# Narrow attention, MLP and two wide attention layers over latent rows

A Trainium2 kernel in raw Bass, and a series of changes to it. Each change is traced through the code, then its result is given.

The kernel runs a narrow attention, an MLP and two wide attention layers over 512 latent rows held in SBUF as `keep["x"]`, inside `Phase`s that each end in an all-engine barrier. In `wide_attentions`, TensorE fills a ring of four PSUM banks in the order of `job_of`. ScalarE writes the high part of most jobs and raises `ring.hi_done`; VectorE subtracts it to get the low part and frees the bank. SP streams the weights of 16 head pairs into two `stage` buffers, and GpSimd splits them into `w` and `wo`, except for pair 0's `w`, which ScalarE and VectorE split themselves. Counting semaphores written out by hand order everything.

## The inputs

The reference program's inputs, by name, type and shape:

~~~text
x: float32 [2, 256, 256]
ctx_2048: float32 [2, 512, 256]
mask_BxS2_ik0: int32 [2, 512]
mask_BxS2_bf1: bool [2, 512]
L0_xattn_q_w: float32 [256, 256]
L0_xattn_q_b: float32 [256]
L0_xattn_kv_w: float32 [256, 512]
L0_xattn_kv_b: float32 [512]
L0_xattn_out_w: float32 [256, 256]
L0_xattn_out_b: float32 [256]
L0_xattn_postnorm_w: float32 [256]
L0_xattn_mlp_w1: float32 [256, 1024]
L0_xattn_mlp_b1: float32 [1024]
L0_xattn_mlp_w2: float32 [1024, 256]
L0_xattn_mlp_b2: float32 [256]
L1_xattn_ln1_scale: float32 [256]
L1_xattn_ln1_offset: float32 [256]
L1_xattn_wq1: float32 [256, 2048]
L1_xattn_bq1: float32 [2048]
L1_xattn_wk1: float32 [256, 2048]
L1_xattn_bk1: float32 [2048]
L1_xattn_wv1: float32 [256, 2048]
L1_xattn_bv1: float32 [2048]
L1_xattn_wo1: float32 [2048, 256]
L1_xattn_bo1: float32 [256]
L1_xattn_bias_k1: float32 [1, 1, 16, 128]
L1_xattn_bias_v1: float32 [1, 1, 16, 128]
L1_xattn_ln2_scale: float32 [256]
L1_xattn_ln2_offset: float32 [256]
L1_xattn_wq2: float32 [256, 2048]
L1_xattn_bq2: float32 [2048]
L1_xattn_wk2: float32 [256, 2048]
L1_xattn_bk2: float32 [2048]
L1_xattn_wv2: float32 [256, 2048]
L1_xattn_bv2: float32 [2048]
L1_xattn_wo2: float32 [2048, 256]
L1_xattn_bo2: float32 [256]
L1_xattn_bias_k2: float32 [1, 1, 16, 128]
L1_xattn_bias_v2: float32 [1, 1, 16, 128]
L1_xattn_ln_mlp_scale: float32 [256]
L1_xattn_ln_mlp_offset: float32 [256]
L1_xattn_w_fc1: float32 [256, 1024]
L1_xattn_b_fc1: float32 [1024]
L1_xattn_w_fc2: float32 [1024, 256]
L1_xattn_b_fc2: float32 [256]
L2_xattn_Wq: float32 [256, 256]
L2_xattn_Wk: float32 [256, 256]
L2_xattn_Wv: float32 [256, 256]
L2_xattn_Wo: float32 [256, 256]
L2_xattn_ln_gamma: float32 [256]
L2_xattn_ln_beta: float32 [256]
L2_xattn_gate: float32 [1]
L3_xattn_ln1_w: float32 [256]
L3_xattn_ln1_b: float32 [256]
L3_xattn_q_w: float32 [256, 256]
L3_xattn_q_b: float32 [256]
L3_xattn_k_w: float32 [256, 256]
L3_xattn_k_b: float32 [256]
L3_xattn_v_w: float32 [256, 256]
L3_xattn_v_b: float32 [256]
L3_xattn_cproj_w: float32 [256, 256]
L3_xattn_cproj_b: float32 [256]
L3_xattn_ln2_w: float32 [256]
L3_xattn_ln2_b: float32 [256]
L3_xattn_fc_w: float32 [256, 1024]
L3_xattn_fc_b: float32 [1024]
L3_xattn_proj_w: float32 [1024, 256]
L3_xattn_proj_b: float32 [256]
~~~

## The kernel

This version passes the check below. Parts that the changes do not touch are left out, as marked.

~~~python
from contextlib import ExitStack
import numpy as np
from concourse import mybir
F32 = mybir.dt.float32
F32R = mybir.dt.float32r
I32 = mybir.dt.int32
U8 = mybir.dt.uint8
ALU = mybir.AluOpType
ACT = mybir.ActivationFunctionType
AX = mybir.AxisListType
P = 128
B = 2
Q = 256
S = 512
D = 256
KT = D // P
ROWS = B * Q
RT = ROWS // P
CT = B * S // P
H = 16
DN = D // H
DW = 128
F = 1024
FT = F // P
PAIRS = H // 2
MASKED = -float(2 ** 100)
def padded(h):
    return 32 * (h // 4) + h % 4
def raw(ap):
    return ap.bitcast(F32)
class Ring:
    def __init__(self, banks, sem, name):
        self.banks = banks
        self.n = len(banks)
        self.full = sem(f"{name}_full")
        self.hi_done = sem(f"{name}_hi_done")
        self.free = [sem(f"{name}_free{i}") for i in range(self.n)]
    def bank(self, job):
        return self.banks[job % self.n]
    def wait_bank(self, pe, job):
        if job >= self.n:
            pe.wait_ge(self.free[job % self.n], job // self.n)
    def wait_evacuated(self, engine, job):
        engine.wait_ge(self.free[job % self.n], job // self.n + 1)
    def freed_by(self, job):
        return self.free[job % self.n]
def product3(nc, out, lhs, rhs, start, stop, loose=False):
    (lh, ll), (rh, rl) = lhs, rhs
    nc.tensor.matmul(out, lh, rh, start=start, stop=False, skip_group_check=loose)
    nc.tensor.matmul(out, lh, rl, start=False, stop=False, skip_group_check=loose)
    return nc.tensor.matmul(out, ll, rh, start=False, stop=stop, skip_group_check=loose)
def both(pair, index):
    return tuple(t[index] for t in pair)
def load_table(nc, keep, function):
    nc.scalar.activation(keep["nowhere"][:, :], keep["ident"][:, 0:1], function)
class Chain:
    def __init__(self, engine, done):
        self.engine, self.done, self.count = engine, done, 0
    def __call__(self, instruction):
        self.count += 1
        instruction.then_inc(self.done, 1)
        self.engine.wait_ge(self.done, self.count)
# ... lines 63 to 76 left out
class Phase:
    def __init__(self, nc, name):
        self.nc, self.name, self.ctx, self.sems = nc, name, ExitStack(), []
    def __enter__(self):
        self.ctx.__enter__()
        return self
    def __exit__(self, *error):
        self.ctx.__exit__(*error)
        if self.sems and not error[0]:
            self.nc.clear_and_free_semaphores(self.sems)
            self.nc.all_engine_barrier()
    def sb(self, name, shape, dt=F32):
        return self.ctx.enter_context(self.nc.sbuf_tensor(f"{self.name}_{name}", shape, dt))
    def hilo(self, name, shape):
        return self.sb(name + "_hi", shape, F32R), self.sb(name + "_lo", shape, F32R)
    def psum(self, n):
        return [self.ctx.enter_context(self.nc.psum_tensor(f"{self.name}_bank{i}", [P, 512], F32)) for i in range(n)]
    def sem(self, name):
        self.sems.append(self.nc.alloc_semaphore(f"{self.name}_{name}"))
        return self.sems[-1]
    def ring(self, banks):
        return Ring(banks, self.sem, "ring")
    def block(self):
        return self.ctx.enter_context(self.nc.Block())
def transpose_context(nc, io, keep):
    with Phase(nc, "prep") as ph:
# ... lines 103 to 109 left out
        def _(sp):
            sp.dma_start(ctx_rows[:, :, :], io["ctx_2048"].rearrange("b (t p) d -> p (b t) d", p=P)).then_inc(loaded, 16)
            sp.dma_start(keep["x"][:, :, :], io["x"].rearrange("b (t p) d -> p (b t) d", p=P)).then_inc(loaded, 16)
        @block.gpsimd
        def _(pool):
            nc.gpsimd.memset(keep["ident"][:, :], 0.0).then_inc(cleared, 1)
            pool.wait_ge(cleared, 1)
            nc.gpsimd.affine_select(out=keep["ident"][:, :], in_=keep["ident"][:, :], compare_op=ALU.not_equal, fill=1.0,
                                    base=0, pattern=[[-1, P]], channel_multiplier=1).then_inc(ident_ready, 1)
# ... lines 119 to 129 left out
        def _(act):
            for job, (to, _, kt, t0) in enumerate(jobs):
                act.wait_ge(ring.full, job + 1)
                nc.scalar.copy(to[0][:, kt, t0 * P:t0 * P + 512], ring.bank(job)[:, :]).then_inc(ring.hi_done, 1)
        @block.vector
        def _(dve):
            for job, (to, _, kt, t0) in enumerate(jobs):
                dve.wait_ge(ring.hi_done, job + 1)
                nc.vector.tensor_tensor(to[1][:, kt, t0 * P:t0 * P + 512], ring.bank(job)[:, :],
                                        raw(to[0][:, kt, t0 * P:t0 * P + 512]), ALU.subtract).then_inc(ring.freed_by(job), 1)
def narrow_attention(nc, io, keep, cfg):
# ... lines 141 to 145 left out
    OCTETS = B * KT
    with Phase(nc, name) as ph:
# ... lines 148 to 164 left out
        TSLOTS = 5
# ... lines 166 to 172 left out
            def wide_wo(at):
                return wide_parts[wide_at[at][0]][:, wide_at[at][1], :]
# ... lines 175 to 184 left out
        scores = ph.ctx.enter_context(nc.psum_tensor(f"{name}_scores", [P, score_slots, slot_width], F32))
        ring = ph.ring(banks)
        q_dram = nc.dram_tensor(f"{name}_q_dram", [OCTETS, 8, DN, 3, Q], F32).ap()
        k_dram = nc.dram_tensor(f"{name}_k_dram", [OCTETS, 8, DN, 3, nk], F32).ap()
        Q_PARTS, K_PARTS = (0, 1, 0), (0, 0, 1)
        mask_dram = nc.dram_tensor(f"{name}_mask_dram", [1, B, nk], F32).ap()
# ... lines 191 to 200 left out
        WEIGHTS = (1, 0, 2, 3, 4)
# ... lines 202 to 213 left out
        HEADS = units * 4
        def key_source(part, kt, b, c0, n):
            src, per = (sources[0], S) if c0 < S else (sources[1], extra)
            at = b * per + (c0 if c0 < S else c0 - S)
            return src[part][:, kt, at:at + n]
        LAG = 3 if nk == S else 2
        def product_before(t):
            return t // 4 - 1 if t % 4 == 1 and t >= 4 else None
        BIAS_UNIT = 2
# ... lines 223 to 230 left out
        def slot_scores(m):
            return scores[:, m % score_slots, 0:nk]
# ... lines 233 to 237 left out
        def _(sp):
            for i in WEIGHTS:
# ... lines 240 to 246 left out
                if i == WEIGHTS[2]:
                    sp.dma_start(gate[:, :], io[cfg["gate"]].partition_broadcast(P)).then_inc(small_loaded, 16)
                    sp.dma_start(out_bias[:, :], io[cfg["out_bias"]].partition_broadcast(P)).then_inc(small_loaded, 16)
            if cfg["bias_values"]:
                for i in range(2):
# ... lines 252 to 298 left out
        @block.gpsimd
        def _(pool):
            if parts and not parts.plain:
                parts.root(nc, pool)
                pool.wait_ge(parts.rstd_ready, 1)
            if extra:
                nc.gpsimd.memset(raw(mask_row[:, :, S:nk]), 0.0).then_inc(padding_set, 1)
            pool.wait_ge(mask_ready, 1)
            for r in range(2):
                if r:
# ... lines 309 to 312 left out
                nc.gpsimd.memset(raw(q_stack[r][:, :, :, :]), 0.0).then_inc(zeroed, 1)
                pool.wait_ge(zeroed, r + 1)
                for a in range(2):
                    nc.gpsimd.memset(raw(q_stack[r][64 * a + 32:64 * a + 64, a, :, :]), 1.0).then_inc(cleared[r], 1)
                pool.wait_ge(cleared[r], 2)
                if r:
                    pool.wait_ge(ring.full, u0)
                nc.gpsimd.memset(raw(k_stack[r][:, :, :]), 0.0).then_inc(cleared[r], 1)
            for m in range(2 * HEADS):
                slot, small = m % probs_slots, m % small_slots
                pool.wait_ge(inverse_done, m // 2 + 1)
                nc.gpsimd.tensor_scalar(probs[:, slot, :], probs[:, slot, :], inverse[:, small:small + 1], 1.0,
                                        ALU.mult, ALU.mult).then_inc(normed, 1)
        @block.tensor
        def _(pe):
# ... lines 328 to 428 left out
        def projected(item):
            if item[0] == "q":
                return [t[:, item[1], :] for t in qT], ROWS, item[1]
            kind, mt, b, c0, n = item
            return [t[:, mt, b * nk + c0:b * nk + c0 + n] for t in kT], n, 2 + mt
        @block.scalar
        def _(act):
# ... lines 436 to 438 left out
            for n, i in enumerate(WEIGHTS[:3]):
                if parts and not parts.plain and n == 2:
                    parts.scale(nc, act, ring)
                act.wait_ge(loaded[i], 16)
                nc.scalar.mul(w[0][i], stage[:, i, :], 1.0 if i else cfg["scale"]).then_inc(w_hi, 1)
            act.wait_ge(bias_ready, 1)
            for job, item in enumerate(front):
                if item == "rows":
# ... lines 447 to 501 left out
        def _(dve):
# ... lines 503 to 508 left out
            for n, i in enumerate(WEIGHTS[:3]):
                dve.wait_ge(w_hi, n + 1)
                nc.vector.scalar_tensor_tensor(w[1][i], stage[:, i, :], 1.0 if i else cfg["scale"], raw(w[0][i]),
                                               ALU.mult, ALU.subtract).then_inc(w_lo, 1)
                if n == 0:
                    dve.wait_ge(bias_loaded, 16)
                    nc.vector.tensor_scalar(bias[:, 0:2], bias[:, 0:2], cfg["scale"], None, ALU.mult).then_inc(bias_ready, 1)
                    dve.wait_ge(mask_loaded, 16)
                    if extra:
                        dve.wait_ge(padding_set, 1)
                    nc.vector.tensor_scalar(mask_row[0:1, :, 0:S], mask_raw[0:1, :].rearrange("o (b s) -> o b s", b=B), 0.0, MASKED,
                                            ALU.is_equal, ALU.mult).then_inc(mask_ready, 1)
                if n == 1 and parts and not parts.plain:
                    parts.split(nc, dve, norm_link, ring, queries)
            dve.wait_ge(bias_ready, 1)
            def low(job, nth, out, col, n):
                dve.wait_ge(ring.hi_done, nth + 1)
                nc.vector.scalar_tensor_tensor(out[1], ring.bank(job)[:, 0:n], bias[:, col:col + 1], raw(out[0]),
                                               ALU.add, ALU.subtract).then_inc(ring.freed_by(job), 1)
            for job, item in enumerate(front):
                if item == "rows":
# ... lines 530 to 585 left out
            for t in range(RT):
# ... lines 587 to 589 left out
                nc.vector.scalar_tensor_tensor(rows, ring.bank(job)[:, 0:D], gate[:, 0:1] if cfg["gated"] else 1.0, rows,
                                               ALU.mult, ALU.add).then_inc(ring.freed_by(job), 1)
class NormParts:
    def __init__(self, ph, lnp, tiles=RT, first=0, tag="", place=None):
        sb = place or ph.sb
        self.lnp, self.tiles, self.first = lnp, tiles, first
# ... lines 596 to 609 left out
    def load(self, sp, io):
        if self.plain:
            return
        sp.dma_start(self.scale_shift[:, :], io[self.lnp]).then_inc(self.cols_loaded, 16)
    def root(self, nc, pool):
        if self.plain:
            return
        nc.gpsimd.memset(self.power[:, :], -0.5).then_inc(self.power_set, 1)
        pool.wait_ge(self.power_set, 1)
        pool.wait_ge(self.shifted_ready, 1)
        nc.gpsimd.tensor_tensor(self.rstd[:, :], self.shifted[:, :], self.power[:, :], ALU.pow).then_inc(self.rstd_ready, 1)
    def statistics(self, nc, link, rows, eps, centred):
        if self.plain:
            return
        row_statistics(nc, link, rows, self.tiles, self.stats, self.moments, self.shifted, eps,
                       centred).then_inc(self.shifted_ready, 1)
    def apply(self, nc, dve, rows, centred):
# ... lines 627 to 629 left out
        for t in range(self.tiles):
            mean = self.moments[:, t, 0:1] if centred else 0.0
            last = nc.vector.tensor_scalar(self.normed[:, t, :], rows[:, t, :], mean, self.rstd[:, t:t + 1],
                                           ALU.subtract, ALU.mult)
        last.then_inc(self.normed_ready, 1)
    def normalise(self, nc, dve, link, rows, eps, centred):
        self.statistics(nc, link, rows, eps, centred)
        self.apply(nc, dve, rows, centred)
    def transpose(self, nc, pe, ring, keep):
        if not self.plain:
            pe.wait_ge(self.normed_ready, 1)
        rows = keep["x"] if self.plain else self.normed
        for job, (kt, t0) in enumerate(self.jobs, self.first):
            ring.wait_bank(pe, job)
            for t in range(4):
                last = nc.tensor.transpose(ring.bank(job)[:, t * P:(t + 1) * P],
                                           rows[:, t0 + t, kt * P:(kt + 1) * P], keep["ident"][:, :])
            last.then_inc(ring.full, 1)
    def scale(self, nc, act, ring):
        if not self.plain:
            act.wait_ge(self.cols_loaded, 16)
        for job, (kt, t0) in enumerate(self.jobs, self.first):
            act.wait_ge(ring.full, job + 1)
            if self.plain:
                nc.scalar.copy(self.whole[:, kt, t0 * P:t0 * P + 512], ring.bank(job)[:, :]).then_inc(ring.hi_done, 1)
                continue
            nc.scalar.activation(self.whole[:, kt, t0 * P:t0 * P + 512], ring.bank(job)[:, :], ACT.Identity,
                                 bias=self.scale_shift[:, 2 + kt:3 + kt],
                                 scale=self.scale_shift[:, kt:kt + 1]).then_inc(ring.hi_done, 1)
    def split(self, nc, dve, link, ring, out):
        for job, (kt, t0) in enumerate(self.jobs, self.first):
# ... lines 661 to 664 left out
def mlp(nc, io, keep, cfg):
    with Phase(nc, cfg["name"]) as ph:
# ... lines 667 to 690 left out
        def down_job(t):
            return down0 + t + (1 if fold and t == RT - 1 else 0)
        @block.sync
        def _(sp):
# ... lines 695 to 705 left out
            if cfg["out"] is not None:
                for t in range(RT):
                    ring.wait_evacuated(sp, down_job(t))
                    sp.dma_start(io["out"].rearrange("b (t p) d -> p (b t) d", p=P)[:, t, :], keep["x"][:, t, :]).then_inc(stored, 16)
                sp.wait_ge(stored, 16 * RT)
        @block.gpsimd
        def _(pool):
            if fold:
                nc.gpsimd.memset(fold.spread[:, :, :, :], 0.0).then_inc(fold.clear, 1)
            parts.root(nc, pool)
            if cfg["context"]:
                context.root(nc, pool)
# ... lines 718 to 776 left out
        def _(dve):
# ... lines 778 to 804 left out
            for t in range(RT):
                job = down_job(t)
                dve.wait_ge(ring.full, job + 1)
                nc.vector.tensor_tensor(keep["x"][:, t, :], ring.bank(job)[:, 0:D], keep["x"][:, t, :],
                                        ALU.add).then_inc(ring.freed_by(job), 1)
class BiasKeyFold:
    def __init__(self, ph):
# ... lines 812 to 817 left out
    def load_cols(self, sp, io):
        for i in range(2):
            sp.dma_start(self.cols[i][:, :, :], io[f"L1_cols{i + 1}"]).then_inc(self.cols_loaded, 16)
    def load(self, sp, io):
        for i in range(2):
            sp.dma_start(self.wq[i][:, :, :], io[f"L1_wqT{i + 1}"]).then_inc(self.loaded[i], 16)
# ... lines 824 to 840 left out
    def turn(self, nc, bank, ident):
        for x in range(2 * KT):
            last = nc.tensor.transpose(bank[:, x * P:(x + 1) * P], self.rows[:, x * P:(x + 1) * P], ident)
        return last
def wide_attentions(nc, io, keep):
    name = "L1a"
    LAYERS = 2
    ALL = LAYERS * PAIRS
    UN = 2 * B
    GL = PAIRS * UN
    SK = S // P
    scale = float(DW) ** -0.5
    QS = [("q", 0), ("q", 1)]
    KV = [("k", 0, 0), ("k", 0, 1), ("k", 1, 0), ("k", 1, 1)] + [("v", t) for t in range(0, CT, 2)]
    PROJ = QS + KV
    def share(p, u):
        if p == PAIRS:
            return KV[2 * u:2 * u + 2]
        if p == PAIRS + 1:
            return QS[u:u + 1]
        return (PROJ[0:3], PROJ[3:6], PROJ[6:8], PROJ[8:10])[u] if p < ALL else []
    with Phase(nc, name) as ph:
# ... lines 863 to 867 left out
        v = [ph.hilo(f"v{j}", [P, CT, 2 * DW]) for j in range(2)]
        cols = [ph.sb(f"cols{i}", [P, 4, H]) for i in range(LAYERS)]
        bk = [ph.sb(f"bk{i}", [P, H]) for i in range(LAYERS)]
        out_bias = [ph.sb(f"out_bias{i}", [P, D]) for i in range(LAYERS)]
        bias_product = [ph.sb(f"bias_product{i}", [P, H]) for i in range(LAYERS)]
        probs = ph.sb("probs", [P, 2, 2, S])
        probsT = [ph.hilo(f"probsT{j}", [P, 2 * SK * P]) for j in range(2)]
        attended = [ph.hilo(f"attended{j}", [P, Q]) for j in range(2)]
        top, neg_max, bias_shifted = ph.sb("top", [P, 2]), ph.sb("neg_max", [P, 2, 2]), ph.sb("bias_shifted", [P, 2, 2])
        row_sum, bias_prob, inverse = ph.sb("row_sum", [P, 2, 2]), ph.sb("bias_prob", [P, 2, 2]), ph.sb("inverse", [P, 2])
        bias_probs = ph.sb("bias_probs", [P, RT, P])
        bias_probsT = ph.sb("bias_probsT", [P, ROWS])
        shared = {}
        def norm_place(what, shape):
            if what not in shared:
                shared[what] = ph.sb(what, shape)
            return shared[what]
        FIRST = KV + ["norm0", "norm1"]
        START = ["norm0", "norm1"] + KV + QS + ["bias_scores"]
        AGAIN = KV[:4] + ["norm0", "norm1"] + KV[4:] + QS + ["bias_scores"]
        job_of, n = {}, 0
        for item in START:
            job_of[(0, item) if item in PROJ else (item, 0)] = n
            n += 1
        for layer in range(LAYERS):
            if layer:
                for item in AGAIN:
                    job_of[(PAIRS + (item in KV), item) if item in PROJ else (item, layer)] = n
                    n += 1
            for gl in range(GL + 1):
                g = layer * GL + gl
                p, u = divmod(g, UN)
                if gl:
                    for qt in range(2):
                        job_of["T", g - 1, qt] = n
                        n += 1
                if gl < GL:
                    for item in share(p + 1, u):
                        job_of[p + 1, item] = n
                        n += 1
                if gl == GL:
                    job_of["bias", layer] = n
                    n += 1
                if gl:
                    job_of["V", g - 1] = n
                    n += 1
        last_projection = lambda p: max(job_of[p, item] for item in PROJ)
        parts = [NormParts(ph, f"L1_ln{i + 1}p", first=job_of["norm0", i], tag=f"of{i}_",
                           place=lambda what, shape: norm_place(what[4:], shape)) for i in range(LAYERS)]
        parts[1].scale_shift = ph.sb("scale_shift_again", [P, 4])
        ones = ph.sb("ones", [P, P])
        banks = ph.psum(4)
        scores = ph.ctx.enter_context(nc.psum_tensor(f"{name}_scores", [P, 2, S], F32))
        sums = ph.ctx.enter_context(nc.psum_tensor(f"{name}_sums", [P, RT, D], F32))
        ring = ph.ring(banks)
        loaded, small_loaded = [ph.sem(f"loaded{j}") for j in range(2)], ph.sem("small_loaded")
        pool_done, w_ready, wo_ready = ph.sem("pool_done"), ph.sem("w_ready"), ph.sem("wo_ready")
        cols_scaled, out_done, scores_full = ph.sem("cols_scaled"), ph.sem("out_done"), ph.sem("scores_full")
        max_done, exp_done, normed, dve_done = ph.sem("max_done"), ph.sem("exp_done"), ph.sem("normed"), ph.sem("dve_done")
        sums_full, sums_free = ph.sem("sums_full"), ph.sem("sums_free")
        first_loaded = [ph.sem(f"first_loaded{c}") for c in range(4)]
        first_hi, first_lo, ones_set = ph.sem("first_hi"), ph.sem("first_lo"), ph.sem("ones_set")
        block = ph.block()
        FIRST_ORDER = (1, 2, 0, 3)
        def unit(g):
            p, u = divmod(g, UN)
            return p % 2, u // B, u % B, 2 * (p % PAIRS) + u // B
        @block.sync
        def _(sp):
            for c in FIRST_ORDER:
                sp.dma_start(stage[0][:, c * 512:(c + 1) * 512],
                             io["L1_w1"][0][:, c * 512:(c + 1) * 512]).then_inc(first_loaded[c], 16)
                if c == 1:
                    for i in range(LAYERS):
                        parts[i].load(sp, io)
                        sp.dma_start(cols[i][:, :, :], io[f"L1_cols{i + 1}"]).then_inc(small_loaded, 16)
                        sp.dma_start(bk[i][:, :], io[f"L1_bk{i + 1}"]).then_inc(small_loaded, 16)
                        sp.dma_start(out_bias[i][:, :], io[f"L1_bo{i + 1}"].partition_broadcast(P)).then_inc(small_loaded, 16)
            for p in range(1, ALL):
                if p == 2:
                    sp.wait_ge(first_lo, 3)
                if p >= 2:
                    sp.wait_ge(wo_ready, p - 1)
                sp.dma_start(stage[p % 2][:, :], io[f"L1_w{p // PAIRS + 1}"][p % PAIRS]).then_inc(loaded[p % 2], 16)
        @block.gpsimd
        def _(pool):
            link = Chain(pool, pool_done)
            nc.gpsimd.memset(ones[:, :], 1.0).then_inc(ones_set, 1)
            nc.gpsimd.memset(bias_probs[:, :, :], 0.0).then_inc(ones_set, 1)
            parts[0].root(nc, pool)
            ring.wait_evacuated(pool, job_of["norm1", 0])
            for p in range(ALL):
                j = p % 2
                if p:
                    pool.wait_ge(loaded[j], 16 * (p // 2 + p % 2))
                    link(nc.gpsimd.tensor_scalar(stage[j][:, 0:512], stage[j][:, 0:512], scale, 1.0, ALU.mult, ALU.mult))
                    if p >= 2:
                        pool.wait_ge(ring.full, last_projection(p - 2) + 1)
                    link(nc.gpsimd.tensor_scalar(w[j][0][:, :], stage[j][:, 0:1536], 1.0, 1.0, ALU.mult, ALU.mult))
                    nc.gpsimd.tensor_tensor(w[j][1][:, :], stage[j][:, 0:1536], raw(w[j][0][:, :]),
                                            ALU.subtract).then_inc(w_ready, 1)
                else:
                    pool.wait_ge(first_loaded[3], 16)
                if p == PAIRS + 1:
                    parts[1].root(nc, pool)
                if p >= 2:
                    pool.wait_ge(out_done, UN * (p - 1))
                part = stage[j][:, 1536:2048]
                link(nc.gpsimd.tensor_scalar(wo[j][0][:, :, :].rearrange("p h n -> p (h n)"), part, 1.0, 1.0, ALU.mult, ALU.mult))
                nc.gpsimd.tensor_tensor(wo[j][1][:, :, :].rearrange("p h n -> p (h n)"), part,
                                        raw(wo[j][0][:, :, :]).rearrange("p h n -> p (h n)"), ALU.subtract).then_inc(wo_ready, 1)
        @block.tensor
        def _(pe):
            def project(p, item):
                j, job = p % 2, job_of[p, item]
                wq, wk, wv = ([t[:, c * 512:(c + 1) * 512].rearrange("p (k n) -> p k n", k=KT) for t in w[j]] for c in range(3))
                ring.wait_bank(pe, job)
                for t in range(2 if item[0] == "v" else 1):
                    for kt in range(KT):
                        if item[0] == "q":
                            out = ring.bank(job)[:, :]
                            lhs, rhs = both(wq, np.s_[:, kt, item[1] * DW:(item[1] + 1) * DW]), both(keep["hT"], np.s_[:, kt, :])
                        elif item[0] == "k":
                            out = ring.bank(job)[:, :]
                            lhs = both(wk, np.s_[:, kt, item[1] * DW:(item[1] + 1) * DW])
                            rhs = both(keep["ctxT"], np.s_[:, kt, item[2] * S:(item[2] + 1) * S])
                        else:
                            out = ring.bank(job)[:, t * 2 * DW:(t + 1) * 2 * DW]
                            lhs = both(keep["ctxT"], np.s_[:, kt, (item[1] + t) * P:(item[1] + t + 1) * P])
                            rhs = both(wv, np.s_[:, kt, :])
                        last = product3(nc, out, lhs, rhs, kt == 0, kt == KT - 1)
                last.then_inc(ring.full, 1)
# ... lines 1000 to 1038 left out
            def bias_probabilities(layer):
                job = job_of["bias", layer]
                ring.wait_bank(pe, job)
                for t in range(RT):
                    last = nc.tensor.transpose(ring.bank(job)[:, t * P:(t + 1) * P], bias_probs[:, t, :], keep["ident"][:, :])
                last.then_inc(ring.full, 1)
            def bias_products(layer):
                ring.wait_evacuated(pe, job_of["bias", layer])
                for t in range(RT):
                    last = nc.tensor.matmul(sums[:, t, :], bias_probsT[:, t * P:(t + 1) * P], keep["bias_values"][:, layer, :],
                                            start=False, stop=True, skip_group_check=True)
                last.then_inc(sums_full, 1)
            def queries(layer):
                p = layer * PAIRS
                ring.wait_evacuated(pe, job_of["norm0", layer])
                ring.wait_evacuated(pe, job_of["norm1", layer])
                if layer == 0:
                    pe.wait_ge(first_lo, 3)
                for item in QS:
                    project(p, item)
                job = job_of["bias_scores", layer]
                ring.wait_bank(pe, job)
                pe.wait_ge(cols_scaled, LAYERS)
                pe.wait_ge(ones_set, 2)
                for t in range(RT):
                    out = ring.bank(job)[:, t * H:(t + 1) * H]
                    for kt in range(KT):
                        nc.tensor.matmul(out, parts[layer].whole[:, kt, t * P:(t + 1) * P], keep["folded"][:, layer, kt, :],
                                         start=kt == 0, stop=False)
                    last = nc.tensor.matmul(out, ones[:, :], bias_product[layer][:, :], start=False, stop=True)
                last.then_inc(ring.full, 1)
            for layer in range(LAYERS):
                if layer:
                    pe.wait_ge(w_ready, PAIRS + 1)
                else:
                    parts[layer].transpose(nc, pe, ring, keep)
                for n, item in enumerate(KV):
                    if n in (0, 4) and layer == 0:
                        pe.wait_ge(first_lo, 1 if n == 0 else 2)
                    project(PAIRS + 1 if layer else 0, item)
                    if n == 3 and layer:
                        parts[layer].transpose(nc, pe, ring, keep)
                queries(layer)
                for gl in range(GL + 1):
                    g = layer * GL + gl
                    p, u = divmod(g, UN)
                    if gl < GL:
                        if u == 0:
                            for item in PROJ:
                                ring.wait_evacuated(pe, job_of[p, item])
                            if gl == 0:
                                ring.wait_evacuated(pe, job_of["bias_scores", layer])
                        score(g)
                    if gl:
                        transposes(g - 1)
                    if gl < GL and p + 1 < ALL:
                        if u == 0:
                            pe.wait_ge(w_ready, p + 1)
                        for item in share(p + 1, u):
                            project(p + 1, item)
                    if gl >= 2:
                        output(g - 2)
                    if gl == GL:
                        bias_probabilities(layer)
                    if gl:
# ... lines 1104 to 1106 left out
        def destination(p, item):
            j = p % 2
            if item[0] == "q":
                return both(q[j], np.s_[:, item[1], :])
            if item[0] == "k":
                return both(k[j], np.s_[:, item[1], item[2] * S:(item[2] + 1) * S])
            return [t[:, item[1]:item[1] + 2, :].rearrange("p t n -> p (t n)") for t in v[j]]
        def bias_of(p, item):
            if item[0] == "v":
                return None
            layer, pl = divmod(p, PAIRS)
            return (cols[layer][:, 0, :] if item[0] == "q" else bk[layer][:, :])[:, 2 * pl + item[1]:2 * pl + item[1] + 1]
        @block.scalar
        def _(act):
            load_table(nc, keep, ACT.Exp)
            def high(job, out, column, n=512):
                act.wait_ge(ring.full, job + 1)
                source = ring.bank(job)[:, 0:n]
                if column is None:
                    nc.scalar.copy(out, source).then_inc(ring.hi_done, 1)
                else:
                    nc.scalar.activation(out, source, ACT.Identity, bias=column).then_inc(ring.hi_done, 1)
            for c in FIRST_ORDER[:3]:
                act.wait_ge(first_loaded[c], 16)
                nc.scalar.mul(w[0][0][:, c * 512:(c + 1) * 512], stage[0][:, c * 512:(c + 1) * 512],
                              1.0 if c else scale).then_inc(first_hi, 1)
                if c == FIRST_ORDER[0]:
                    parts[0].scale(nc, act, ring)
            act.wait_ge(small_loaded, 48 * LAYERS)
            for layer in range(LAYERS):
                p0 = layer * PAIRS
                for n, item in enumerate(KV):
                    p = p0 + 1 if layer else 0
                    high(job_of[p, item], destination(p, item)[0], bias_of(p, item))
                    if n == 3 and layer:
                        parts[layer].scale(nc, act, ring)
                act.wait_ge(cols_scaled, LAYERS)
                for item in QS:
                    high(job_of[p0, item], destination(p0, item)[0], bias_of(p0, item))
                job = job_of["bias_scores", layer]
                act.wait_ge(ring.full, job + 1)
                nc.scalar.mul(keep["bias_scores"][:, :, :].rearrange("p t h -> p (t h)"), ring.bank(job)[:, 0:RT * H],
                              scale).then_inc(ring.hi_done, 1)
                for gl in range(GL + 1):
                    g = layer * GL + gl
                    p, u = divmod(g, UN)
                    if gl:
                        for qt in range(2):
                            high(job_of["T", g - 1, qt], probsT[(g - 1) % 2][0][:, qt * 512:(qt + 1) * 512], None)
                    if gl < GL:
                        act.wait_ge(max_done, g + 1)
                        for qt in range(2):
# ... lines 1159 to 1171 left out
        def _(dve):
            link = Chain(dve, dve_done)
            highs = [0]
            def low(job, out, column, n=512):
                highs[0] += 1
                dve.wait_ge(ring.hi_done, highs[0])
                source = ring.bank(job)[:, 0:n]
                if column is None:
                    nc.vector.tensor_tensor(out[1], source, raw(out[0]), ALU.subtract).then_inc(ring.freed_by(job), 1)
                else:
                    nc.vector.scalar_tensor_tensor(out[1], source, column, raw(out[0]), ALU.add,
                                                   ALU.subtract).then_inc(ring.freed_by(job), 1)
            def low_weights(n, c):
                dve.wait_ge(first_hi, n)
                part = np.s_[:, c * 512:(c + 1) * 512]
                nc.vector.scalar_tensor_tensor(w[0][1][part], stage[0][part], 1.0 if c else scale, raw(w[0][0][part]),
                                               ALU.mult, ALU.subtract).then_inc(first_lo, 1)
            def split_norm(layer):
                norm = parts[layer]
                for job, (kt, t0) in enumerate(norm.jobs, norm.first):
                    highs[0] += 1
                    hi, lo, whole = (t[:, kt, t0 * P:t0 * P + 512] for t in (*keep["hT"], norm.whole))
                    dve.wait_ge(ring.hi_done, highs[0])
                    link(nc.vector.tensor_copy(hi, whole))
                    nc.vector.tensor_tensor(lo, whole, raw(hi), ALU.subtract).then_inc(ring.freed_by(job), 1)
            for layer in range(LAYERS):
                p0 = layer * PAIRS
                if layer:
                    dve.wait_ge(sums_full, layer)
                    for t in range(RT):
                        last = nc.vector.tensor_tensor(keep["x"][:, t, :], sums[:, t, :], keep["x"][:, t, :], ALU.add)
                    last.then_inc(sums_free, 1)
                    dve.wait_ge(sums_free, layer)
                parts[layer].normalise(nc, dve, link, keep["x"], 1e-5, True)
                if layer == 0:
                    for n, c in enumerate(FIRST_ORDER[:3]):
                        low_weights(n + 1, c)
                        if n == 0:
                            split_norm(layer)
                    dve.wait_ge(small_loaded, 48 * LAYERS)
                    for i in range(LAYERS):
                        last = nc.vector.tensor_tensor(bias_product[i][:, :], cols[i][:, 0, :], cols[i][:, 1, :], ALU.mult)
                    link(last)
                    for i in range(LAYERS):
                        nc.vector.tensor_scalar(cols[i][:, 0, :], cols[i][:, 0, :], scale, None, ALU.mult).then_inc(cols_scaled, 1)
                    dve.wait_ge(ones_set, 2)
                for n, item in enumerate(KV):
                    p = p0 + 1 if layer else 0
                    low(job_of[p, item], destination(p, item), bias_of(p, item))
                    if n == 3 and layer:
                        split_norm(layer)
                dve.wait_ge(cols_scaled, LAYERS)
                for item in QS:
                    low(job_of[p0, item], destination(p0, item), bias_of(p0, item))
                job = job_of["bias_scores", layer]
                highs[0] += 1
                dve.wait_ge(ring.hi_done, highs[0])
                last = nc.vector.tensor_scalar(keep["neg_bias_scores"][:, :, :], keep["bias_scores"][:, :, :], -1.0, None, ALU.mult)
                last.then_inc(ring.freed_by(job), 1)
                ring.wait_evacuated(dve, job)
                for gl in range(GL + 1):
                    g = layer * GL + gl
                    p, u = divmod(g, UN)
                    s = g % 2
                    if gl < GL:
                        j, hh, b, h = unit(g)
                        dve.wait_ge(scores_full, g + 1)
                        link(nc.vector.tensor_reduce(top[:, :], scores[:, :, :], AX.X, ALU.max))
                        link(nc.vector.scalar_tensor_tensor(neg_max[:, s, :], top[:, :], -1.0, keep["neg_bias_scores"][:, 2 * b:2 * b + 2, h],
                                                            ALU.mult, ALU.min))
                        nc.vector.tensor_tensor(bias_shifted[:, s, :], keep["bias_scores"][:, 2 * b:2 * b + 2, h], neg_max[:, s, :],
                                                ALU.add).then_inc(max_done, 1)
                    if gl:
                        for qt in range(2):
                            low(job_of["T", g - 1, qt], [t[:, qt * 512:(qt + 1) * 512] for t in probsT[(g - 1) % 2]], None)
                    if gl < GL:
                        dve.wait_ge(exp_done, 3 * (g + 1))
                        link(nc.vector.tensor_tensor(inverse[:, :], row_sum[:, s, :], bias_prob[:, s, :], ALU.add))
                        link(nc.vector.reciprocal(inverse[:, :], inverse[:, :]))
                        nc.vector.tensor_tensor(bias_probs[:, 2 * b:2 * b + 2, padded(h)], bias_prob[:, s, :], inverse[:, :], ALU.mult)
                        for qt in range(2):
                            nc.vector.tensor_scalar(probs[:, s, qt, :], probs[:, s, qt, :], inverse[:, qt:qt + 1], None,
                                                    ALU.mult).then_inc(normed, 1)
                        for item in share(p + 1, u):
                            low(job_of[p + 1, item], destination(p + 1, item), bias_of(p + 1, item))
                    if gl == 3:
                        dve.wait_ge(parts[layer].normed_ready, 1)
                        for t in range(RT):
                            last = nc.vector.tensor_tensor(keep["x"][:, t, :], keep["x"][:, t, :], out_bias[layer][:, :], ALU.add)
                        link(last)
                    if gl:
                        j, hh, b, h = unit(g - 1)
                        low(job_of["V", g - 1], both(attended[(g - 1) % 2], np.s_[:, :]), cols[layer][:, 2, h:h + 1], Q)
            dve.wait_ge(sums_full, LAYERS)
            for t in range(RT):
                nc.vector.tensor_tensor(keep["x"][:, t, :], sums[:, t, :], keep["x"][:, t, :], ALU.add)
def program(nc, io):
    with ExitStack() as ctx:
        def sb(name, shape, dt=F32):
            return ctx.enter_context(nc.sbuf_tensor(name, shape, dt))
        keep = {"x": sb("x_rows", [P, RT, D]), "sum": sb("sum_rows", [P, RT, D]), "ident": sb("ident", [P, P]), "nowhere": sb("nowhere", [P, 1]),
                "bias_scores": sb("bias_scores", [P, RT, H]), "neg_bias_scores": sb("neg_bias_scores", [P, RT, H]),
                "bias_values": sb("bias_values", [P, 2, D]), "folded": sb("folded", [P, 2, KT, H])}
        for name, n in (("ctxT", B * S), ("latT", ROWS)):
            keep[name + "_at"] = nc.sbuf_base
            keep[name] = sb(name + "_hi", [P, KT, n], F32R), sb(name + "_lo", [P, KT, n], F32R)
        keep["stored"] = ctx.enter_context(nc.semaphore("stored"))
        keep["hT"] = keep["latT"]
        transpose_context(nc, io, keep)
        narrow_attention(nc, io, keep, dict(
            name="L0a", nk=S + Q, nan_if_masked=False, queries=keep["latT"], keys=[keep["ctxT"], keep["latT"]], mask="mask_ik0", mask_dtype=I32,
            w="L0_w", bias="L0_bias", out_bias="L0_bo", gate="L2_gate", gated=False, scale=1.0 / DN, in_place=False, bias_values=True, rows=False, lnp=None))
        mlp(nc, io, keep, dict(name="L0m", rows="sum", lnp="L0_lnp", eps=1e-6, centred=False, w="L0_wm", b1="L0_b1", b2="L0_b2",
                               gelu=ACT.Gelu_apprx_tanh, out=None, fold=True, context=None))
# ... lines 1286 to 1298 left out
def kernel(**inputs):
# ... lines 1300 to 1302 left out
    def tiles(w):
        return w.reshape(-1, P, w.shape[1]).transpose(1, 0, 2)
    def columns(vector):
        return vector.reshape(-1, P).T
    def padded_heads(w):
        out = np.zeros((H, 32, w.shape[1]), w.dtype)
        out[:, 0:DN] = w.reshape(H, DN, -1)
        return out.reshape(H * 32, -1)
    def narrow(q, k, v, o):
        return np.concatenate([tiles(w).reshape(P, -1, 512) for w in (q, k, v, padded_heads(o))], axis=1)
    def narrow_bias(q, k, v):
        return np.concatenate([columns(q), columns(k), columns(padded_heads(v[:, None])[:, 0])], axis=1)
    def mlp_weights(w1, w2):
        return np.concatenate([tiles(w).reshape(P, -1, 512) for w in (w1, w2)], axis=1)
# ... lines 1317 to 1350 left out
    for name, value in t.items():
        arrays[f"in_{name}"] = np.ascontiguousarray(value)
        io[name] = nc.dram_tensor(f"in_{name}", value.shape, mybir.dt.from_np(value.dtype), kind="ExternalInput").ap()
    io["out"] = nc.dram_tensor("out_x", (B, Q, D), F32, kind="ExternalOutput").ap()
# ... lines 1355 to 1358 left out
~~~

## The check

Each version is built for the chip and then run in the instruction-level simulator with its race detector on. The run must end, and the outputs must be finite and agree with the reference within bounds. A version can fail by a data race (a PSUM bank conflict among them), a semaphore race, a deadlock, NaN or inf, wrong values, a read of memory that it has not written, or a refusal by the build. The simulator fills memory that was never written with NaN and refuses most reads of bytes that still belong to an earlier tile.

## Change 1, to the kernel above

~~~diff
--- before.py
+++ after.py
@@ -955,7 +955,6 @@
             nc.gpsimd.memset(ones[:, :], 1.0).then_inc(ones_set, 1)
             nc.gpsimd.memset(bias_probs[:, :, :], 0.0).then_inc(ones_set, 1)
             parts[0].root(nc, pool)
-            ring.wait_evacuated(pool, job_of["norm1", 0])
             for p in range(ALL):
                 j = p % 2
                 if p:
~~~

The change removes GpSimd's wait for the evacuation of job `norm1` of layer 0, ahead of its weight loop. Two things are to be checked: whether the bytes GpSimd writes early in `wo[0]`, `stage[1]` and `w[1]` are free of pending accesses by other engines, and whether `first_loaded[3]` and `loaded[j]` alone order GpSimd's reads of `stage` after the DMAs.

At p = 0 GpSimd writes `wo[0]`; at p = 1 it scales `stage[1][:, 0:512]` and fills `w[1]` and `wo[1]`. The work that the removed wait covered uses `normed`, `whole`, `keep["hT"]` and banks 0 and 1, while ScalarE and VectorE split `stage[0][:, 0:1536]` into `w[0]`. None of these is a buffer GpSimd writes there. TensorE first projects from `w[1]` after `pe.wait_ge(w_ready, p + 1)`. The first rewrite, `w[0]` at p = 2, keeps its own wait for `ring.full` at 11 + 1 = 12, which covers two norm jobs, eight `KV` and two `QS`.

`first_loaded[3]` is raised only by the DMA of chunk 3, columns 1536 to 2047, exactly the `part` read at p = 0. For p = 1 to 4, `16 * (p // 2 + p % 2)` gives 16, 16, 32, 32, one full 16 per DMA into that `stage`. The Trainium skill's page "DMA: Bandwidth & Descriptors" warns about two DMAs in flight on one semaphore; `sp.wait_ge(wo_ready, p - 1)` holds each reload until GpSimd has finished pair p - 2, so that cannot occur.

Verdict: it passes the check.

Result: the version passed the check.

## Change 2, on top of change 1

~~~diff
--- before.py
+++ after.py
@@ -883,7 +883,7 @@
                 shared[what] = ph.sb(what, shape)
             return shared[what]
         FIRST = KV + ["norm0", "norm1"]
-        START = ["norm0", "norm1"] + KV + QS + ["bias_scores"]
+        START = KV[:4] + ["norm0", "norm1"] + KV[4:] + QS + ["bias_scores"]
         AGAIN = KV[:4] + ["norm0", "norm1"] + KV[4:] + QS + ["bias_scores"]
         job_of, n = {}, 0
         for item in START:
@@ -926,7 +926,7 @@
         max_done, exp_done, normed, dve_done = ph.sem("max_done"), ph.sem("exp_done"), ph.sem("normed"), ph.sem("dve_done")
         sums_full, sums_free = ph.sem("sums_full"), ph.sem("sums_free")
         first_loaded = [ph.sem(f"first_loaded{c}") for c in range(4)]
-        first_hi, first_lo, ones_set = ph.sem("first_hi"), ph.sem("first_lo"), ph.sem("ones_set")
+        first_hi, first_lo, ones_set, bias_ready = ph.sem("first_hi"), ph.sem("first_lo"), ph.sem("ones_set"), ph.sem("bias_ready")
         block = ph.block()
         FIRST_ORDER = (1, 2, 0, 3)
         def unit(g):
@@ -1069,13 +1069,11 @@
             for layer in range(LAYERS):
                 if layer:
                     pe.wait_ge(w_ready, PAIRS + 1)
-                else:
-                    parts[layer].transpose(nc, pe, ring, keep)
                 for n, item in enumerate(KV):
                     if n in (0, 4) and layer == 0:
                         pe.wait_ge(first_lo, 1 if n == 0 else 2)
                     project(PAIRS + 1 if layer else 0, item)
-                    if n == 3 and layer:
+                    if n == 3:
                         parts[layer].transpose(nc, pe, ring, keep)
                 queries(layer)
                 for gl in range(GL + 1):
@@ -1129,17 +1127,15 @@
                 act.wait_ge(first_loaded[c], 16)
                 nc.scalar.mul(w[0][0][:, c * 512:(c + 1) * 512], stage[0][:, c * 512:(c + 1) * 512],
                               1.0 if c else scale).then_inc(first_hi, 1)
-                if c == FIRST_ORDER[0]:
-                    parts[0].scale(nc, act, ring)
             act.wait_ge(small_loaded, 48 * LAYERS)
+            act.wait_ge(cols_scaled, LAYERS)
             for layer in range(LAYERS):
                 p0 = layer * PAIRS
                 for n, item in enumerate(KV):
                     p = p0 + 1 if layer else 0
                     high(job_of[p, item], destination(p, item)[0], bias_of(p, item))
-                    if n == 3 and layer:
+                    if n == 3:
                         parts[layer].scale(nc, act, ring)
-                act.wait_ge(cols_scaled, LAYERS)
                 for item in QS:
                     high(job_of[p0, item], destination(p0, item)[0], bias_of(p0, item))
                 job = job_of["bias_scores", layer]
@@ -1205,21 +1201,21 @@
                 if layer == 0:
                     for n, c in enumerate(FIRST_ORDER[:3]):
                         low_weights(n + 1, c)
-                        if n == 0:
-                            split_norm(layer)
                     dve.wait_ge(small_loaded, 48 * LAYERS)
                     for i in range(LAYERS):
-                        last = nc.vector.tensor_tensor(bias_product[i][:, :], cols[i][:, 0, :], cols[i][:, 1, :], ALU.mult)
-                    link(last)
-                    for i in range(LAYERS):
+                        link(nc.vector.tensor_tensor(bias_product[i][:, :], cols[i][:, 0, :], cols[i][:, 1, :], ALU.mult))
                         nc.vector.tensor_scalar(cols[i][:, 0, :], cols[i][:, 0, :], scale, None, ALU.mult).then_inc(cols_scaled, 1)
+                    dve.wait_ge(cols_scaled, LAYERS)
                     dve.wait_ge(ones_set, 2)
+                dve.wait_ge(parts[layer].normed_ready, 1)
+                for t in range(RT):
+                    last = nc.vector.tensor_tensor(keep["x"][:, t, :], keep["x"][:, t, :], out_bias[layer][:, :], ALU.add)
+                last.then_inc(bias_ready, 1)
                 for n, item in enumerate(KV):
                     p = p0 + 1 if layer else 0
                     low(job_of[p, item], destination(p, item), bias_of(p, item))
-                    if n == 3 and layer:
+                    if n == 3:
                         split_norm(layer)
-                dve.wait_ge(cols_scaled, LAYERS)
                 for item in QS:
                     low(job_of[p0, item], destination(p0, item), bias_of(p0, item))
                 job = job_of["bias_scores", layer]
@@ -1253,11 +1249,6 @@
                                                     ALU.mult).then_inc(normed, 1)
                         for item in share(p + 1, u):
                             low(job_of[p + 1, item], destination(p + 1, item), bias_of(p + 1, item))
-                    if gl == 3:
-                        dve.wait_ge(parts[layer].normed_ready, 1)
-                        for t in range(RT):
-                            last = nc.vector.tensor_tensor(keep["x"][:, t, :], keep["x"][:, t, :], out_bias[layer][:, :], ALU.add)
-                        link(last)
                     if gl:
                         j, hh, b, h = unit(g - 1)
                         low(job_of["V", g - 1], both(attended[(g - 1) % 2], np.s_[:, :]), cols[layer][:, 2, h:h + 1], Q)
~~~

The change moves layer 0's norm jobs behind the first four `KV` items, adds `out_bias` to `keep["x"]` earlier, and moves the `cols_scaled` waits. Two things are to be checked: whether TensorE, ScalarE and VectorE all take the jobs in `START`'s order, and whether the `out_bias` additions are ordered after the reads that fill `normed` and before the additions of `sums`.

`START` numbers the four `k` items 0 to 3, the norms 4 and 5, `v` 6 to 9, `QS` 10 and 11 and `bias_scores` 12. TensorE transposes, ScalarE scales and VectorE splits under the same `if n == 3:`, so `scale` waits for `ring.full` 5 and 6 and `highs[0]` reaches 5 and 6 there. Job 4 needs one count on `free[0]`, given by job 0. VectorE reaches both `cols_scaled` increments using GpSimd's `rstd_ready`, the loads and three `first_hi` counts, which ScalarE issues before its new wait.

In `apply`, the last subtraction that reads `rows` raises `normed_ready`, and VectorE waits for that before adding `out_bias`, itself covered by `small_loaded` at 96. The additions of `sums` come later on VectorE, behind `sums_full`. Between them stand `split_norm`'s two `link` copies, each awaited. In layer 1 the `sums_free` wait puts the earlier sum ahead of `normalise`.

Verdict: it passes the check.

Result: the version passed the check.

## Change 3, on top of change 2

~~~diff
--- before.py
+++ after.py
@@ -1057,8 +1057,7 @@
                     project(p, item)
                 job = job_of["bias_scores", layer]
                 ring.wait_bank(pe, job)
-                pe.wait_ge(cols_scaled, LAYERS)
-                pe.wait_ge(ones_set, 2)
+                pe.wait_ge(bias_ready, layer + 1)
                 for t in range(RT):
                     out = ring.bank(job)[:, t * H:(t + 1) * H]
                     for kt in range(KT):
~~~

The change replaces TensorE's waits on `cols_scaled` and `ones_set` before the bias-score matmuls with one wait on `bias_ready`. Two things are to be checked: whether `bias_ready` at `layer + 1` implies that VectorE's writes of `bias_product[layer]` have landed, and whether it also implies that GpSimd's memset of `ones` has completed.

`bias_ready` is raised once per layer, by the last `out_bias` addition. In layer 0, VectorE first issues `bias_product[0]` and `bias_product[1]`, each through `link`, which attaches an increment of `dve_done` to the product and waits for that count. Both products have therefore completed before VectorE reaches the additions. Count 1 covers them, and count 2, asked for in layer 1, comes later still.

GpSimd raises `ones_set` once for the memset of `ones` and once for that of `bias_probs`. VectorE passes `dve.wait_ge(ones_set, 2)` in the layer 0 block, ahead of the additions, and 2 needs both memsets. `bias_ready` at 1 or more therefore carries the completed `ones` to TensorE. `cols`, the other thing `cols_scaled` covered, is not an operand of these matmuls.

The new wait cannot stall. In each layer VectorE performs the additions before its `KV` evacuations and `split_norm`, and `queries` has already waited for the evacuation of `norm0` and `norm1`, so the count is reached by then.

Verdict: it passes the check.

Result: the version passed the check.

## Change 4, to the kernel above

~~~diff
--- before.py
+++ after.py
@@ -883,7 +883,7 @@
                 shared[what] = ph.sb(what, shape)
             return shared[what]
         FIRST = KV + ["norm0", "norm1"]
-        START = ["norm0", "norm1"] + KV + QS + ["bias_scores"]
+        START = KV[:4] + ["norm0", "norm1"] + KV[4:] + QS + ["bias_scores"]
         AGAIN = KV[:4] + ["norm0", "norm1"] + KV[4:] + QS + ["bias_scores"]
         job_of, n = {}, 0
         for item in START:
~~~

The change renumbers the jobs in `START` so that `norm0` and `norm1` follow the first four `KV` items, leaving the engines' code as it was. Two things are to be checked: whether `ring.wait_bank` in `parts[0].transpose` waits only on jobs TensorE has already issued, and whether ScalarE's `ring.full` thresholds match the order in which TensorE finishes jobs.

The new `START` gives the first four `KV` items jobs 0 to 3 and the norms jobs 4 and 5. TensorE still calls `parts[layer].transpose(nc, pe, ring, keep)` before any `KV` projection in layer 0. Its first `ring.wait_bank` is for job 4, so it waits for `free[0]` at 4 // 4 = 1. That count was meant to come from job 0, a projection that stands behind this wait on TensorE's queue.

ScalarE calls `parts[0].scale` after its first weight chunk and waits for `ring.full` at 4 + 1 = 5. TensorE has issued no job, so the count is 0. Even with a free bank, the transposes would be the first and second jobs finished, not the fifth and sixth; this second fault is met behind TensorE's own wait.

The circle closes in VectorE. VectorE has to raise `free[0]` for job 0, and it sits in `split_norm` waiting for `ring.hi_done` at 1. ScalarE must supply that from `scale`, which waits on TensorE. GpSimd stops too, asking for 2 on `free[1]`, and SP waits for `first_lo` 3 while it stands at 1.

Verdict: it deadlocks.

Result: the version deadlocked.

~~~text
DeadlockException: Deadlock detected!
simulate(): machine quiescent with 54 timeline(s) still parked — deadlock:
  core 0 I-2803: parked on SemWait { wait: SyncWait { sync_type: semaphore, id: 139, ant_name: Some("L1a_first_lo"), wait_mode: sem_ge_imm, wait_value: Some(3), wait_reg: None }, receive_overhead_ns: 0 }
  core 0 I-2840: parked on SemWait { wait: SyncWait { sync_type: semaphore, id: 116, ant_name: Some("L1a_ring_free1"), wait_mode: sem_ge_imm, wait_value: Some(2), wait_reg: None }, receive_overhead_ns: 8 }
  core 0 I-3015: parked on DeviceAcquire { device: Engine { engine: PE, component: WAIT_STAGE }, role: OTHER, parts: DeviceParts { mask: 65535, mode: 0 } }
[cut]
~~~

## Change 5, to the kernel above

~~~diff
--- before.py
+++ after.py
@@ -1070,13 +1070,11 @@
             for layer in range(LAYERS):
                 if layer:
                     pe.wait_ge(w_ready, PAIRS + 1)
-                else:
-                    parts[layer].transpose(nc, pe, ring, keep)
                 for n, item in enumerate(KV):
                     if n in (0, 4) and layer == 0:
                         pe.wait_ge(first_lo, 1 if n == 0 else 2)
                     project(PAIRS + 1 if layer else 0, item)
-                    if n == 3 and layer:
+                    if n == 3:
                         parts[layer].transpose(nc, pe, ring, keep)
                 queries(layer)
                 for gl in range(GL + 1):
~~~

The change makes TensorE issue layer 0's norm transposes after the fourth `KV` projection, as it does in layer 1. Two things are to be checked: whether `ring.full` at `job + 1` means that the bank `parts[0].scale` reads holds that job's transposes, and whether each `ring.wait_bank` of those four projections waits only on jobs TensorE has already issued.

`START` still numbers `norm0` and `norm1` 0 and 1 and the first `KV` item 2, and `parts[0].scale` still runs on ScalarE right after the first weight chunk. For job 0 it waits for `ring.full` at 1 and then reads `ring.bank(0)`. TensorE now begins with `project(0, item)` for job 2, which needs no free bank and only `first_lo` at 1. Its last matmul raises `ring.full` to 1, having written bank 2. ScalarE passes its wait and reads bank 0, into which this phase has put nothing; its bytes are still those of an earlier phase's tile. The simulator refuses that read, and a chip would turn stale sums into `whole`.

Jobs 2 and 3 need no bank wait, but job 4 asks for `free[0]` at 1, the release of job 0, which TensorE has not issued yet. That is a second fault. The run breaks at the first, because job 2 alone has already raised `ring.full` to 1, and `free[0]` first rises when VectorE follows the `ring.hi_done` of the faulty read.

Verdict: it reads memory that it has not written, or goes out of bounds.

Result: the version read memory that it had not written, or went out of bounds.

~~~text
RuntimeError: Attempt to read data for psum tensor L1a_bank0 (id: 14) accessed memory that's potentially conflicting with
  - L0m_bank0 (line 93, 
~~~
